# Modulated attention layer followed by a routed mixture-of-experts feed-forward block

A Trainium2 kernel in raw Bass, and a series of changes to it. Each change is traced through the code, then its result is given.

The kernel builds one list of events, `plan`, and every engine walks that list in the same order, issuing only its own part of each event. Most matrix products run on the tensor engine as three matmuls over high and low float32r parts (`mm3`); for a hidden chunk the scalar engine writes the activated high part and the vector engine subtracts it to get the low part. In the feed-forward phase each batch takes `NC + 1` = 21 chunks, and `w2` and `acc` follow `w1` by `LAG` chunks. Counting semaphores order the engines: `mf`, `mh` and `me` follow the shared PSUM banks by event number, `s_f1`, `s_gh` and `s_gl` follow the hidden chunks, and `s_o` and `s_ac` follow the expert sums in `PT`. Buffers allocated after the `att` stack closes reuse the attention buffers' SBUF columns.

## The inputs

The reference program's inputs, by name, type and shape:

~~~text
L0_attn_x: float32 [4, 512, 256]
L0_attn_W_K: float32 [16, 128, 256]
L0_attn_W_Q: float32 [16, 128, 256]
L0_attn_W_V: float32 [16, 128, 256]
L0_attn_W_O: float32 [256, 2048]
L0_ffn_down_w: float32 [256, 128]
L0_ffn_down_b: float32 [128]
L0_ffn_up_w: float32 [128, 256]
L0_ffn_up_b: float32 [256]
L0_ffn_router_w: float32 [256, 8]
L0_ffn_router_b: float32 [8]
L0_ffn_shared_w1: float32 [128, 128]
L0_ffn_shared_b1: float32 [128]
L0_ffn_shared_w2: float32 [128, 128]
L0_ffn_shared_b2: float32 [128]
L0_ffn_core_w: float32 [256, 256]
L0_ffn_core_b: float32 [256]
L0_ffn_e0_w1: float32 [128, 128]
L0_ffn_e0_b1: float32 [128]
L0_ffn_e0_w2: float32 [128, 128]
L0_ffn_e0_b2: float32 [128]
L0_ffn_e1_w1: float32 [128, 256]
L0_ffn_e1_b1: float32 [256]
L0_ffn_e1_w2: float32 [256, 128]
L0_ffn_e1_b2: float32 [128]
L0_ffn_e2_w1: float32 [128, 384]
L0_ffn_e2_b1: float32 [384]
L0_ffn_e2_w2: float32 [384, 128]
L0_ffn_e2_b2: float32 [128]
L0_ffn_e3_w1: float32 [128, 512]
L0_ffn_e3_b1: float32 [512]
L0_ffn_e3_w2: float32 [512, 128]
L0_ffn_e3_b2: float32 [128]
L0_ffn_e4_w1: float32 [128, 128]
L0_ffn_e4_b1: float32 [128]
L0_ffn_e4_w2: float32 [128, 128]
L0_ffn_e4_b2: float32 [128]
L0_ffn_e5_w1: float32 [128, 256]
L0_ffn_e5_b1: float32 [256]
L0_ffn_e5_w2: float32 [256, 128]
L0_ffn_e5_b2: float32 [128]
L0_ffn_e6_w1: float32 [128, 384]
L0_ffn_e6_b1: float32 [384]
L0_ffn_e6_w2: float32 [384, 128]
L0_ffn_e6_b2: float32 [128]
L0_ffn_e7_w1: float32 [128, 512]
L0_ffn_e7_b1: float32 [512]
L0_ffn_e7_w2: float32 [512, 128]
L0_ffn_e7_b2: float32 [128]
L0_c: float32 [4, 256]
L0_wmod: float32 [256, 1536]
~~~

## The kernel

This version passes the check below. Parts that the changes do not touch are left out, as marked.

~~~python
from contextlib import ExitStack
import concourse.bass as bass
from concourse import mybir
F32 = mybir.dt.float32
F32R = mybir.dt.float32r
U32 = mybir.dt.uint32
ALU = mybir.AluOpType
ACT = mybir.ActivationFunctionType
AX = mybir.AxisListType
B, S, D, H, DH = 4, 512, 256, 16, 128
NU = B * H
NG = 4
HID = [128, 256, 384, 512, 128, 256, 384, 512]
NC = sum(HID) // 128
ORDER = [3, 2, 0, 1, 4, 5, 6, 7]
PLACE = [n for n, e in enumerate(ORDER) for _ in range(HID[e] // 128)]
LAG = 4
FIRST_ACC = 6
EULER = 2.718281828459045
WARM = 60, 16, 12
INV = 1.0 / float(DH) ** 0.5
BIG = 3.0e38
F_W1, F_DOWN, F_CORE, F_SH1, F_SH2, F_UP, F_RT = 0, 2560, 2816, 3328, 3456, 3584, 3840
F_END = 3856
W2_END = NC * 128
C_ID, C_MASK, C_EXM, C_IOTA, C_COST, C_RB, C_ONE, C_END = 0, 128, 640, 800, 808, 816, 824, 832
B_DOWN, B_SH1, B_B1, B_SH2, B_END = 0, 1, 2, 22, 23
P_OFF = [0, 128, 384, 768]
S_AT = [(1, 0), (2, 256), (1, 128), (0, 0)]
S_ORDER = [(1, [0, 2]), (0, [3]), (2, [1])]
T_BLK = [(0, 4), (4, 3), (8, 2), (7, 1)]
def unit(u):
    return u // 16, (u % 16) // 4, u % 4
# ... lines 34 to 36 left out
    def put(where, i, *events):
        where.setdefault(i, []).extend(events)
# ... lines 39 to 73 left out
        def add(*events):
            for ev in events:
                plan.append(ev)
                if steps and ev[0] in ("S", "q", "wo", "z", "v"):
                    plan.extend(steps.pop(0))
# ... lines 79 to 89 left out
             ("rs", 0, 2), ("pt", u - 1), ("ra",), ("wx", u // 2 - 2, 1), ("b1",), ("dn", 0), ("z", u - 2)]
    return plan + [("norm", u), ("ty", u), ("tr", u), ("z", u - 1), ("ld", 22)]
def ffn_plan():
    last = NU // 2 - 1
    at = {}
    def put(t, j, *events):
        at.setdefault((t, j), []).extend(events)
    put(0, 0, ("rs", 0, 3), ("rs", 0, 4), ("rs", 0, 5))
    put(0, 1, ("wo", last - 1, 0), ("rs", 0, 6), ("rs", 0, 7))
    put(0, 2, ("wo", last - 1, 1), ("rs", 0, 8), ("rs", 0, 9))
    put(0, 3, ("wh", 21))
    put(0, 4, ("rs", 0, 10), ("rs", 0, 11), ("rs", 0, 12))
    put(0, 5, ("rs", 0, 13), ("rs", 0, 14), ("pt", NU - 1))
    put(0, 6, ("wh", 22))
    put(0, 7, ("z", NU - 1))
    put(0, 8, ("wt", 0), ("wl", 0), ("wl", 1), ("wl", 2), ("st", 6, 0), ("st", 6, 1))
    put(0, 9, ("wo", last, 0), ("st", 6, 2), ("st", 6, 3))
    put(0, 10, ("wo", last, 1), ("wl", 3), ("nm", 6, 0))
    put(0, 11, ("nm", 6, 1), ("d0", 0))
    put(0, 12, ("d0", 1))
    put(0, 13, ("dn", 1), ("h2", 2, 0), ("d0", 2))
    put(0, 15, ("h2", 2, 1))
    for k, j in enumerate((14, 15, 15, 16)):
        put(0, j, ("st", 7, k))
    put(0, 17, ("nm", 7, 0), ("dta", 0))
    put(0, 18, ("nm", 7, 1), ("dta", 1))
    put(0, 19, ("dta", 2), ("xb", 0))
    put(0, 20, ("h2", 3, 0))
    put(1, 0, ("dt",))
    put(1, 4, ("h2", 3, 1))
    put(1, 5, ("D", 0))
    put(1, 6, ("hs", 0, 0))
    put(1, 8, ("gx", 0, 0), ("hs", 0, 1))
    put(1, 10, ("gx", 0, 1))
    for b, n in ((1, 5), (2, 23), (3, 44)):
        def at_(i, *events):
            put(*divmod(i, NC + 1), *events)
        at_(n, ("r", b))
        at_(n + 1, ("rs", b, 1), ("rs", b, 2))
        for c in range(4):
            at_(n + 2 + c, ("rp", b, c))
        late = (8, 8, 8, 9, 11, 11, 11, 14, 14, 14, 15, 15) if b == 1 else (8, 8, 8, 11, 14, 14, 14, 17, 17, 17, 18, 18)
        for k, m in enumerate(late, 3):
            at_(n + m, ("rs", b, k))
        at_(n + (21 if b > 1 else 17), ("wt", b))
    for t in range(1, B):
        late = 3 * (t == 1)
        put(t, 3, ("D", t))
        put(t, 6 + late // 3, ("o", t - 1))
        put(t, 8 + late, ("up", t - 1, 0))
        put(t, 9 + late, ("hs", t, 0))
        put(t, 10 + late, ("up", t - 1, 1))
        put(t, 11 + late, ("gx", t, 0), ("hs", t, 1))
        put(t, 13 + late, ("gx", t, 1))
        if t + 1 < B:
            put(t, 17, ("dn", t + 1))
            put(t, 19, ("xb", t))
    put(B - 1, 18, ("xb", B - 1))
    chunks = B * (NC + 1)
    plan, later = [], []
    for n in range(chunks + LAG + 1):
        m = n - LAG
        if 0 <= m < chunks and EXP_OF(m) != EXP_OF(m + 1) and EXP_OF(m) != (0, 1) or m == FIRST_ACC:
            t, e = EXP_OF(m) if m != FIRST_ACC else (0, 1)
            plan.append(("acc", t, e))
            if e and 8 * t + e + 3 < 8 * B:
                later.append(8 * t + e + 3)
        while later and ("wt", later[0] // 8) in plan and ("wl", 3) in plan:
            plan.append(("wl", later.pop(0)))
        if n < chunks:
            plan.append(("w1", n))
        if LAG <= n < chunks + LAG:
            plan.append(("w2", m))
        plan += at.get(divmod(n, NC + 1), [])
    plan += [("ug", B - 1, 0), ("ug", B - 1, 1), ("o", B - 1), ("up", B - 1, 0), ("up", B - 1, 1)]
    return plan
def EXP_OF(n):
    t, j = divmod(n, NC + 1)
    return t, (0 if j == 0 else 1 + PLACE[j - 1])
MISC = {"h": True, "q": True, "k": True, "v": True, "z": True, "wo": False, "h2": True, "r": False,
        "dn": True, "up": False, "wt": False, "D": False, "mg": False, "ms": False, "dt": False}
BY_V = (0, 1, 21, 22)
ACT_NM = ((0, 1), (1, 0), (1, 1))
OWN = [("acc", B - 1, 8)]
def build(nc, x, ct, wmod, wat, wfa, wfb, cst, bcol, b2, ub, cb, out, scr, scw):
    attention = attention_plan()
    plan = attention + ffn_plan()
    use, rd, last_of, bank_no, used_before = {}, {}, {}, {}, {}
    for n, ev in enumerate(plan):
        if ev[0] in MISC:
            use[ev] = len(use)
            free = range(5 if n < len(attention) else 2)
            bank_no[ev] = min(free, key=lambda k: use[last_of[k]] if k in last_of else -1)
            used_before[ev] = last_of.get(bank_no[ev])
            last_of[bank_no[ev]] = ev
            if MISC[ev[0]]:
                rd[ev] = len(rd)
    accs = [ev for ev in plan if ev[0] in ("acc",)]
    acc_no = {ev[1:]: n for n, ev in enumerate(accs)}
    last_chunk = {}
    first_chunk = {}
# ... lines 191 to 193 left out
    with ExitStack() as ctx:
        def sb(name, cols, dt=F32, parts=128):
            return ctx.enter_context(nc.sbuf_tensor(name, [parts, cols], dt))
        def sem(name):
            return ctx.enter_context(nc.semaphore(name))
        hh, hl = sb("hh", 4096, F32R), sb("hl", 4096, F32R)
        W = [sb("W0", 8192, F32R), sb("W1", 8192, F32R)]
        X = sb("X", 4096)
# ... lines 202 to 225 left out
        with ExitStack() as att:
            def sa(name, cols, dt=F32):
                return att.enter_context(nc.sbuf_tensor(name, [128, cols], dt))
            qk = sa("qk", 2048, F32R)
            PB = sa("PB", 1280)
            pt0 = sa("pth0", 1280, F32R), sa("ptl0", 1280, F32R)
            vh, vl = sa("vh", 2048, F32R), sa("vl", 2048, F32R)
            pt1 = sa("pth1", 1280, F32R), sa("ptl1", 1280, F32R)
            pth, ptl = [pt0[0], pt1[0]], [pt0[1], pt1[1]]
            zt = sa("zt", 2048, F32R)
        ur = sb("ur", 2048, F32R)
        Gr = sb("Gr", 4096, F32R)
        G4h = sb("G4h", 512, F32R)
        gob = sb("gob", 256)
        ol, oh = sb("ol", 512, F32R), sb("oh", 512, F32R)
        wgw, G4l = sb("wgw", 512, F32R), sb("G4l", 512, F32R)
        prod = sb("prod", 1024)
        gxh, gxl = sb("gxh", 2048, F32R), sb("gxl", 2048, F32R)
        PS = [ctx.enter_context(nc.psum_tensor(f"S{n}", [128, 512], F32)) for n in range(3)]
        PT = [ctx.enter_context(nc.psum_tensor(f"T{n}", [128, 512], F32)) for n in range(2)]
        M = [ctx.enter_context(nc.psum_tensor(f"M{n}", [128, 512], F32)) for n in range(3)]
        HID_AT = PS + M[2:]
        ident = cc[:, C_ID:C_ID + 128]
        Yt = gab[:, 1024:2304]
        mask = cc[:, C_MASK:C_MASK + 512]
        s_x = [sem(f"s_x{b}") for b in range(B)]
        s_xh, s_nb = sem("s_xh"), sem("s_nb")
        s_ct, s_wm, s_wm2, s_c, s_b, s_bc, s_g, s_gb = (sem(n) for n in ("s_ct", "s_wm", "s_wm2", "s_c", "s_b", "s_bc", "s_g", "s_gb"))
        s_st = [sem("s_st0"), sem("s_st1")]
        s_wh, s_wl, s_wd, s_w1 = sem("s_wh"), sem("s_wl"), sem("s_wd"), sem("s_w1")
        s_sil, s_mod, s_mc, s_gr, s_gd = (sem(n) for n in ("s_sil", "s_mod", "s_mc", "s_gr", "s_gd"))
# ... lines 257 to 275 left out
        def bank(ev):
            return (M + PT)[bank_no[ev]]
        def hi_done(eng, n):
            eng.wait_ge(s_w1, 1) if n == 1 else eng.wait_ge(s_wh, n + (n == 0))
        def lo_done(eng, n):
            if n in BY_V:
                eng.wait_ge(s_wd, 1 + BY_V.index(n))
            else:
                eng.wait_ge(s_wl, n - 1)
        def hT(b, k):
            s = slice(b * 1024 + k * 512, b * 1024 + k * 512 + 512)
            return hh[:, s], hl[:, s]
        def hTc(b, k, c):
            s = slice(b * 1024 + k * 512 + c * 128, b * 1024 + k * 512 + c * 128 + 128)
            return hh[:, s], hl[:, s]
        def wt(slot, at, n):
            return W[slot][:, at:at + n], W[slot][:, 4096 + at:4096 + at + n]
        def z_half(u, c2):
            e = u % 2
            return 2 * e + c2 if u // 2 % 2 == 0 else e + 2 * c2
        def zs(u):
            if u == NU - 2:
                both = ur[:, 1024:2048].rearrange("p (s a n) -> p s a n", s=2, a=2)
                return both[:, :, 0], both[:, :, 1]
            n, m = z_half(u, 0), z_half(u, 1)
            both = zt[:].rearrange("p (s a n) -> p s a n", s=4, a=2)[:, n:m + 1:m - n]
            return both[:, :, 0], both[:, :, 1]
        def zc(u, c2, c):
            if u == NU - 2:
                o = 1024 + c2 * 512 + 128 * c
                return ur[:, o:o + 128], ur[:, o + 256:o + 384]
            o = z_half(u, c2) * 512 + 128 * c
            return zt[:, o:o + 128], zt[:, o + 256:o + 384]
        def P_blocks(i, j0, n):
            a = P_OFF[i] + 128 * j0
            return PB[:, a:a + 128 * n].rearrange("p (j s c) -> p j c s", s=32, c=4)
        def Y_blocks(k, n):
            return Yt.rearrange("p (c k r) -> p k c r", c=4, k=10)[:, k:k + 3 * n - 2:3]
        def pt_block(t, j):
            k, n = T_BLK[j]
            return t[:].rearrange("p (b k r) -> p k b r", b=4, k=10)[:, k:k + n]
        def u_at(t):
            o = (t % 2) * 1024
            return ur[:, o:o + 512], ur[:, o + 512:o + 1024]
        def gx_at(t, k):
            o = (t % 2) * 1024 + k * 512
            return gxh[:, o:o + 512], gxl[:, o:o + 512]
        def acc_at(t):
            return stage[:, 1024 + (t % 2) * 512:1536 + (t % 2) * 512]
        def Gs(n):
            k = (n + 2) % 5
            if k == 4:
                return G4h[:], G4l[:]
            return Gr[:, k * 1024:k * 1024 + 512], Gr[:, k * 1024 + 512:k * 1024 + 1024]
        def wb_at(i):
            o = (i % 4 > 1) * 512
            return (gab if i % 4 in (0, 3) else tmp)[:, o:o + 512]
        def wT(t):
            return rows_r[0:96, (t % 2) * 512:512 + (t % 2) * 512]
        def wF(t):
            return fb[0:8, 0:512]
        def xn_at(ev):
            return stage[:, 0:1024] if ev[:2] in (("h2", 2), ("h2", 3)) else tmp[:]
        def lane(pair, a, n):
            return pair[0][:, a:a + n], pair[1][:, a:a + n]
        def piece(n):
            if n < 16:
                return wat[n // 4][:, (n % 4) * 1024:(n % 4) * 1024 + 1024], (n // 4) % 2, (n % 4) * 1024, 1024
            if n < 20:
                a = (n - 16) * 1024
                w = min(1024, F_END - a)
                return wfa[:, a:a + w], 0, a, w
            a = (n - 20) * 1024
            w = min(1024, W2_END - a)
            return wfb[:, a:a + w], 1, a, w
        def piece_after(n):
            if n < 8:
                return None
            if n < 20:
                return ("wo", 8 * (n // 4) - 9, 1)
            return (("q", NU - 1), ("k", NU - 1), ("v", NU // 2 - 1, 1))[n - 20]
# ... lines 357 to 359 left out
        def _(sp):
            def load(n):
                src, _, _, w = piece(n)
                sp.dma_start(stage[:, (n % 2) * 1024:(n % 2) * 1024 + w], src).then_inc(s_st[n % 2], 16)
            def load_x(b):
                sp.dma_start(X[:, b * 1024:b * 1024 + 1024], x[:, b * 1024:b * 1024 + 1024]).then_inc(s_x[b], 16)
            for n, done in enumerate((s_x[0], s_xh)):
                sp.dma_start(X[:, 512 * n:512 * n + 512], x[:, 512 * n:512 * n + 512]).then_inc(done, 16)
            sp.dma_start(cc[:, 0:128], cst[:, 0:128]).then_inc(s_id, 16)
            sp.dma_start(PB[:, 0:1024], wmod[:, 0:1024]).then_inc(s_wm, 16)
            load(0)
            load(1)
            sp.dma_start(cc[:, 128:], cst[:, 128:]).then_inc(s_c, 16)
            load_x(1)
            sp.dma_start(X[:, 2048:4096], wmod[:, 1024:3072]).then_inc(s_wm2, 16)
            for ev in plan:
                if ev[0] == "ms":
                    sp.wait_ge(mf, use[ev] + 1)
                    load_x(2)
                    load_x(3)
                elif ev[0] == "ld":
                    n = ev[1]
                    lo_done(sp, n - 2)
                    load(n)
                elif ev[0] == "wt":
                    t = ev[1]
                    sp.wait_ge(me, use[ev] + 1)
                    sp.dma_start(scw[8 * t:8 * t + 8, :], wF(t)).then_inc(s_ws[t], 16)
                elif ev[0] == "wl":
                    i = ev[1]
                    sp.wait_ge(s_ws[i // 8], 16)
                    if i in (0, 3):
                        sp.wait_ge(me, use[("wo", NU // 2 - 5 + 4 * (i == 3), 1)] + 1)
                    elif i < 3:
                        sp.wait_ge(mf, use[("h2", 1, 1)] + 1)
                    else:
                        sp.wait_ge(s_ac, acc_no[divmod(i - 4, 8)[0], (i - 4) % 8 + 1] + 1)
                    row = i // 8 * 8 + ORDER[i % 8]
                    sp.dma_start(wb_at(i), scw[row:row + 1, :].broadcast_to([128, 512])).then_inc(s_wb[i % 4], 16)
                elif ev[0] == "tr":
                    u = ev[1]
                    sp.wait_ge(s_ty, u + 1)
                    if u >= 2:
                        sp.wait_ge(mf, use[("z", u - 2)] + 1)
                    for b in range(4):
                        src = Yt[32 * b:32 * b + 32, :].rearrange("p (c n) -> p c n", c=4)
                        sp.dma_start(ptl[u % 2][:, 320 * b:320 * b + 320].bitcast(F32), src).then_inc(s_pt[u % 2], 16)
                elif ev == ("z", NU - 1):
                    sp.wait_ge(s_gd, 32)
                    sp.wait_ge(s_pt[1], 64 * (NU // 2))
                    flat = scr[1].rearrange("(o b) n -> o (b n)", o=1)
                    sp.dma_start(gab[:, 1024:2048], flat.broadcast_to([128, 1024])).then_inc(s_gb, 16)
                elif ev[0] == "up" and (ev[2] == 1 or ev[1] == B - 1):
                    _, t, c = ev
                    sp.wait_ge(s_fin, 2 * t + c + 1)
                    s = slice(t * 1024 + 512 * c * (t == B - 1), t * 1024 + 512 * (c + 1))
                    sp.dma_start(out[:, s], X[:, s]).then_inc(s_out, 16)
            sp.wait_ge(s_out, 16 * (B + 1))
        @block.gpsimd
        def _(pool):
            pool.memset(rs[:, 12:16], -0.5).then_inc(s_mh, 1)
            pool.memset(ebase[:], float(EULER)).then_inc(s_mh, 1)
            pool.dma_start(bc[:], bcol).then_inc(s_bc, 16)
# ... lines 423 to 428 left out
            for ev in plan:
                if ev[0] == "st" and ev[2] == 3:
                    if ln_no == 0:
                        pool.wait_ge(s_mh, 2)
                    pool.wait_ge(s_ve, ln_no + 1)
                    pool.tensor_tensor(rs[:, 4:8], rs[:, 0:4], rs[:, 12:16], ALU.pow).then_inc(s_r0, 1)
                    ln_no += 1
                if ev[0] == "mg":
                    rg, g1, g2 = fb[0:4, 0:512], gab[0:4, 0:512], gab[0:4, 512:1024]
                    pool.wait_ge(s_ob, 2)
                    pool.wait_ge(me, use[ev] + 1)
                    pool.tensor_scalar(g2, rg, 0.0, 0.5, ALU.is_ge, ALU.subtract).then_inc(s_gr, 1)
                    pool.wait_ge(s_gr, 1)
                    pool.tensor_tensor(g1, rg, g2, ALU.mult).then_inc(s_gr, 1)
                    pool.wait_ge(s_gr, 2)
                    pool.tensor_scalar(g1, g1, 0.125, 4.0, ALU.max, ALU.mult).then_inc(s_gr, 1)
# ... lines 445 to 519 left out
        def _(act):
            act.dma_start(sil[:, 0:8], ct).then_inc(s_ct, 16)
            def exps(u, ns):
                for n in ns:
                    bk, chunks = S_ORDER[n]
                    act.wait_ge(s_M, 3 * u + n + 1)
                    if u > 0 and n == 0:
                        act.wait_ge(s_ty, u)
                    for i in chunks:
                        w = 128 * (i + 1)
                        a = S_AT[i][1]
                        ins = act.activation(PB[:, P_OFF[i]:P_OFF[i] + w], PS[bk][:, a:a + w], ACT.Exp,
                                             bias=nb[:, i:i + 1], scale=-1.0, accum_out=sm[:, i:i + 1])
                    ins.then_inc(s_E, 1)
            for ev in plan:
# ... lines 535 to 538 left out
                elif kind == "b1":
                    act.wait_ge(s_bc, 16)
                    act.activation(g0[:, 0:20], bc[:, B_B1:B_B1 + 20], ACT.Gelu).then_inc(s_g0, 1)
                elif kind == "wh" and ev[1] != 1:
                    n = ev[1]
                    _, slot, a, w = piece(n)
                    act.wait_ge(s_st[n % 2], 16 * (n // 2 + 1))
                    if piece_after(n):
                        act.wait_ge(mf, use[piece_after(n)] + 1)
                    act.copy(wt(slot, a, w)[0], stage[:, (n % 2) * 1024:(n % 2) * 1024 + w]).then_inc(s_wh, 1)
                elif kind == "nm" and ev[1:] in ACT_NM:
                    _, n, k = ev
# ... lines 551 to 559 left out
                elif kind in ("h", "h2"):
# ... lines 561 to 566 left out
                    scale = modt[:, o + 8 + 4 * k + b:o + 9 + 4 * k + b]
                    act.activation(hT(b, k)[0], bank(ev)[:], ACT.Identity, bias=bias, scale=scale).then_inc(mh, 1)
                    act.activation(bank(ev)[:], bank(ev)[:], ACT.Identity, bias=bias, scale=scale).then_inc(s_v, 1)
                elif kind == "norm":
                    u = ev[1]
# ... lines 572 to 602 left out
                elif kind == "dn":
# ... lines 604 to 607 left out
                    act.activation(u_at(t)[0], bank(ev)[:], ACT.Gelu,
                                   bias=bc[:, B_DOWN:B_DOWN + 1]).then_inc(mh, 1)
                    act.activation(bank(ev)[:], bank(ev)[:], ACT.Gelu,
                                   bias=bc[:, B_DOWN:B_DOWN + 1]).then_inc(s_v, 1)
                elif kind == "gx":
                    _, t, k = ev
                    act.wait_ge(s_xl, 2 * t + k)
                    if t >= 2:
                        act.wait_ge(mf, use[("up", t - 2, 1)] + 1)
                    act.wait_ge(s_hs, 2 * t + k + 1)
                    act.activation(stage[:, 512:1024], stage[:, 0:512], ACT.Gelu).then_inc(s_v, 1)
                    act.activation(gx_at(t, k)[0], stage[:, 0:512], ACT.Gelu).then_inc(s_xg, 1)
                elif kind == "w1":
                    n = ev[1]
                    t, j = divmod(n, NC + 1)
                    bias = bc[:, B_SH1:B_SH1 + 1] if j == 0 else bc[:, B_B1 + j - 1:B_B1 + j]
                    if n == 3:
                        act.wait_ge(s_ty, NU)
                    act.wait_ge(s_f1, n + 1)
                    act.activation(Gs(n)[0], HID_AT[n % 4][:], ACT.Gelu, bias=bias).then_inc(s_gh, 1)
                    act.activation(HID_AT[n % 4][:], HID_AT[n % 4][:], ACT.Gelu, bias=bias).then_inc(s_v, 1)
        @block.tensor
        def _(pe):
            def mm3(o, lhs, rhs, start, stop, **kw):
                pe.matmul(o, lhs[0], rhs[0], start=start, stop=False, **kw)
                pe.matmul(o, lhs[0], rhs[1], start=False, stop=False, **kw)
                return pe.matmul(o, lhs[1], rhs[0], start=False, stop=stop, **kw)
            pe.wait_ge(s_z, 1)
            def warm(n):
                for _ in range(n):
                    pe.matmul(PT[0][:, 0:128], Dz[:], Dz[:], start=True, stop=True)
            warm(WARM[0])
            ln_no = 0
            for ev in plan:
# ... lines 642 to 718 left out
                elif kind == "z":
# ... lines 720 to 725 left out
                    else:
                        pe.wait_ge(s_pl, 2 * u + 2 - 2 * (u > NU - 2))
                    for j in range(4):
                        ins = mm3(o[:, 128 * j:512], (vh[:, va + 256 * j:va + 256 * j + 128],
# ... lines 730 to 743 left out
                elif kind == "r":
                    b = ev[1]
                    lo_done(pe, 19)
                    pe.wait_ge(me, use[("h2", b, 1)] + 1)
                    both = W[0][:].rearrange("p (a n) -> p a n", a=2)
                    for c in range(4):
# ... lines 750 to 755 left out
                elif kind == "dn":
                    t = ev[1]
                    lo_done(pe, 19)
                    pe.wait_ge(me, use[("h2", t, 1)] + 1)
                    for k in range(2):
                        ins = mm3(o[:], wt(0, F_DOWN + 128 * k, 128), hT(t, k), k == 0, k == 1)
                    ins.then_inc(mf, 1)
                elif kind == "w1":
                    n = ev[1]
                    t, j = divmod(n, NC + 1)
                    if j == 0:
                        pe.wait_ge(me, use[("dn", t)] + 1)
                    if n >= 4:
                        pe.wait_ge(s_gl, n - 3)
                    elif n == 3:
                        pe.wait_ge(me, use[last_of[2]] + 1)
                    else:
                        pe.wait_ge(s_E, 3 * NU)
                    a = F_SH1 if j == 0 else F_W1 + 128 * (j - 1)
                    mm3(HID_AT[n % 4][:], wt(0, a, 128), u_at(t), True, True).then_inc(s_f1, 1)
                elif kind == "w2":
                    n = ev[1]
                    t, j = divmod(n, NC + 1)
                    X_ = acc_no[EXP_OF(n)]
                    first, last = first_chunk[EXP_OF(n)] == n, last_chunk[EXP_OF(n)] == n
                    pe.wait_ge(s_gl, n + 1)
                    if t == 0 and j and (j - 1) % 8 == 0:
                        lo_done(pe, 20 + (j - 1) // 8)
                    if first:
                        pe.wait_ge(s_ac, X_ - 1) if X_ >= 2 else pe.wait_ge(me, use[last_of[3 + X_]] + 1)
                    w = wt(0, F_SH2, 128) if j == 0 else wt(1, 128 * (j - 1), 128)
                    ins = mm3(PT[X_ % 2][:], w, Gs(n), first, last)
# ... lines 788 to 801 left out
                elif kind == "dt":
                    pe.wait_ge(s_dc, 1)
                    pe.matmul(o[0:8, 256:384], cc[0:48, C_ONE:C_ONE + 8], bx[:], start=True, stop=True).then_inc(mf, 1)
                elif kind == "wt":
                    t = ev[1]
# ... lines 807 to 811 left out
                elif kind == "D":
                    t = ev[1]
                    pe.wait_ge(me, use[("wt", t)] + 1)
                    pe.wait_ge(me, use[("dt",)] + 1)
                    pe.matmul(o[:], Dm[:], wT(t), start=True, stop=True).then_inc(mf, 1)
                elif kind == "ug":
                    _, t, c2 = ev
                    o = bank(("up", t, c2))
                    pe.wait_ge(me, use[used_before[("up", t, c2)]] + 1)
                    pe.wait_ge(s_xl, 2 * t + 2)
                    for c in range(2):
# ... lines 823 to 826 left out
                elif kind == "up":
                    _, t, c2 = ev
                    pe.wait_ge(s_xl, 2 * t + 2)
                    for c in range(2):
                        cx = 2 * c2 + c
                        oo = o[:, 256 * c:256 * c + 256]
                        for k in range(2 if t < B - 1 else 0):
                            mm3(oo, lane(gx_at(t, k), 128 * cx, 128), wt(0, F_CORE + 256 * k, 256), k == 0, False)
                        pe.wait_ge(s_oc, t + 1 + (c2 if t == B - 1 else 0))
                        ins = mm3(oo, lane((oh, ol), 128 * cx, 128), wt(0, F_UP, 256), False, c == 1 or t < B - 1)
                    ins.then_inc(mf, 1)
        @block.vector
        def _(v):
            chain = [0]
            s_l = ctx.enter_context(nc.semaphore("s_l"))
            def link(ins):
                chain[0] += 1
                ins.then_inc(s_l, 1)
                v.wait_ge(s_l, chain[0])
            def bcast(ap, shape):
                return ap.broadcast_to(shape)
            def per(ap):
                return bcast(ap.rearrange("p (a n) -> p a n", n=1), [128, 4, 8])
            def router(ev, b, k):
                L, e0, pr = rt[:, 0:32], rt[:, 32:64], rt[:, 64:96]
                L3, e3, pr3 = (a.rearrange("p (a n) -> p a n", a=4) for a in (L, e0, pr))
                mx = rt[:, 96:100]
                ee, ga_, gb_ = rt[:, 168:172], rt[:, 172:176], rt[:, 176:180]
                rb, co, io = (cc[:, a:a + 8].rearrange("p (a n) -> p a n", a=1) for a in (C_RB, C_COST, C_IOTA))
                io4 = bcast(io, [128, 4, 8])
                top = [rt[:, 128 + 8 * c:136 + 8 * c] for c in range(4)]
                if k == 0:
                    v.wait_ge(mf, use[ev] + 1)
                    if b:
                        v.wait_ge(s_rt, 15 * b)
                    o = bank(ev)[:, 0:64].rearrange("p (a n) -> p a n", a=4)
                    link(v.tensor_tensor(L3, o[:, :, 0:8], bcast(rb, [128, 4, 8]), ALU.add))
                    v.tensor_tensor(L3, L3, o[:, :, 8:16], ALU.add).then_inc(me, 1)
                    v.wait_ge(me, use[ev] + 1)
                    return v.tensor_tensor(L3, L3, bcast(co, [128, 4, 8]), ALU.subtract)
                if k == 1:
                    return v.tensor_reduce(mx, L3, AX.X, ALU.max)
                if k == 2:
                    return v.tensor_tensor(e3, L3, per(mx), ALU.subtract)
                if k == 3:
                    v.wait_ge(s_le, 5 * b) if b else v.wait_ge(s_ra, 1)
                    return v.tensor_reduce(mx, pr3, AX.X, ALU.add)
                if k == 4:
                    return v.reciprocal(mx, mx)
                if k == 5:
                    return v.tensor_tensor(pr3, pr3, per(mx), ALU.mult)
                if k == 6:
                    for c in range(4):
                        ins = v.max(top[c], pr[:, 8 * c:8 * c + 8])
                    return ins
                if k == 7:
                    for c in range(4):
                        ins = v.max_index(ru[:, 8 * c:8 * c + 8], top[c], pr[:, 8 * c:8 * c + 8])
                    return ins
                if k == 8:
                    return v.tensor_copy(L, ru[:])
                if k == 9:
                    return v.tensor_tensor(rt[:, 160:164], rt[:, 129:160:8], rt[:, 128:160:8], ALU.subtract)
                if k == 10:
                    v.wait_ge(s_le, 5 * b + 1)
                    return v.tensor_scalar(ga_, ee, 1.0, None, ALU.add)
                if k == 11:
                    return v.reciprocal(ga_, ga_)
                if k == 12:
                    v.tensor_tensor(e3, io4, per(L[:, 0:32:8]), ALU.is_equal)
                    v.tensor_tensor(pr3, io4, per(L[:, 1:32:8]), ALU.is_equal)
                    return v.tensor_tensor(gb_, ga_, ee, ALU.mult)
                if k == 13:
                    v.tensor_tensor(e3, e3, per(ga_), ALU.mult)
                    return v.tensor_tensor(pr3, pr3, per(gb_), ALU.mult)
                w = wg[:, 32 * b:32 * b + 32]
                link(v.tensor_tensor(w.rearrange("p (a n) -> p a n", a=4), e3, pr3, ALU.add))
                w4 = w.rearrange("p (c a n) -> p c a n", c=4, a=1)
                o4 = wgw[:, 0:384].rearrange("p (c a n) -> p c a n", c=4, a=3)
                if b:
                    v.wait_ge(mf, use[("wt", b - 1)] + 1)
                link(v.tensor_copy(o4[:, :, 0:2, 0:8], w4.broadcast_to([128, 4, 2, 8])))
                return v.tensor_tensor(o4[:, :, 2:3, 0:8], w4, o4[:, :, 0:1, 0:8].bitcast(F32), ALU.subtract)
            def silu():
                v.wait_ge(s_ct, 16)
                v.wait_ge(s_sil, 1)
                link(v.tensor_scalar(sil[:, 16:24], sil[:, 8:16], 1.0, None, ALU.add))
                link(v.reciprocal(sil[:, 16:24], sil[:, 16:24]))
                v.tensor_tensor(sil[:, 16:24], sil[:, 16:24], sil[:, 0:8], ALU.mult).then_inc(s_sil, 1)
            xv = 0
            for ev in plan:
# ... lines 918 to 944 left out
                elif kind == "st":
                    _, n, k = ev
                    b = n % B
                    if k == 0:
                        if n < B:
                            v.wait_ge(s_x[b], 16)
                        else:
                            v.wait_ge(s_y, 2 * (25 + 2 * b) + 2)
                        if n:
                            v.wait_ge(s_xn, 2 * n)
# ... lines 955 to 965 left out
                    else:
                        v.wait_ge(s_st_, 3 * n + 3)
                        v.tensor_scalar(rs[:, 0:4], mv[:, 1:8:2], 1e-5, None, ALU.add).then_inc(s_ve, 1)
                elif kind == "nb":
                    n = ev[1]
                    v.wait_ge(s_r0, n + 1)
                    v.scalar_tensor_tensor(out=rs[:, 8:12], in0=mv[:, 0:8:2], scalar=-1.0, in1=rs[:, 4:8],
                                           op0=ALU.mult, op1=ALU.mult).then_inc(s_nb, 1)
                elif kind == "nm" and ev[1:] not in ACT_NM:
                    _, n, k = ev
# ... lines 976 to 987 left out
                elif kind in ("h", "h2"):
# ... lines 989 to 991 left out
                    v.wait_ge(mh, rd[ev] + 1)
                    v.wait_ge(s_v, xv)
                    v.tensor_tensor(lo, bank(ev)[:], hi.bitcast(F32), ALU.subtract).then_inc(me, 1)
                elif kind in ("q", "k", "v", "z"):
                    v.wait_ge(mh, rd[ev] + 1)
# ... lines 997 to 1006 left out
                    src = bank(ev)[:].rearrange("p (s n) -> p s n", s=2) if kind == "z" else bank(ev)[:]
                    v.tensor_tensor(lo, src, hi.bitcast(F32), ALU.subtract).then_inc(me, 1)
                    if ev == ("z", NU - 3):
                        v.tensor_scalar(wgw[:, 0:384], cc[:, 0:384], 0.0, None, ALU.mult)
# ... lines 1011 to 1042 left out
                elif ev == ("pt", NU - 2):
                    for c in range(2):
                        s = slice(640 * c, 640 * c + 640)
                        v.wait_ge(s_ph, 2 * NU - 3 + c)
                        v.tensor_tensor(ptl[0][:, s], ptl[0][:, s].bitcast(F32), pth[0][:, s].bitcast(F32),
                                        ALU.subtract).then_inc(s_pv, 1)
                elif kind == "wo":
                    _, p, c2 = ev
                    b = unit(2 * p)[1]
                    v.wait_ge(mf, use[ev] + 1)
                    if p:
                        v.wait_ge(s_y, 2 * p + c2 - 1)
                    if p == 0:
                        v.wait_ge(s_g, 16)
                    if p == NU // 2 - 1:
                        v.wait_ge(s_ws[0], 16)
                    ga = gab[:, b * 256:b * 256 + 256].rearrange("p (a n) -> p a n", a=1)
                    v.tensor_tensor(fb[:, c2 * 512:c2 * 512 + 512].rearrange("p (a n) -> p a n", a=2),
                                    bank(ev)[:].rearrange("p (a n) -> p a n", a=2), bcast(ga, [128, 2, 256]),
                                    ALU.mult).then_inc(me, 1)
                elif kind in ("r", "rs"):
                    b, k = ev[1], (0 if kind == "r" else ev[2])
                    if k:
                        v.wait_ge(s_rt, 15 * b + k)
                    router(ev, b, k).then_inc(s_rt, 1)
                elif kind == "d0":
                    k = ev[1]
                    gz = g0[:, 20:180].rearrange("p (a n) -> p a n", n=8)
                    z3 = g0z[:].rearrange("p (a n) -> p a n", n=16)
                    if k == 0:
                        v.wait_ge(s_g0, 1)
                        a = g0[:, 0:20].rearrange("p (a n) -> p a n", n=1)
                        ex = cc[:, C_EXM:C_EXM + 160].rearrange("p (a n) -> p a n", n=8)
                        v.tensor_tensor(gz, ex, bcast(a, [128, 20, 8]), ALU.mult).then_inc(s_d0, 1)
                    elif k == 1:
                        v.wait_ge(s_d0, 1)
                        v.tensor_copy(z3[:, :, 0:8], gz).then_inc(s_d0, 1)
                    else:
                        v.wait_ge(s_d0, 2)
                        v.tensor_tensor(z3[:, :, 8:16], gz, z3[:, :, 0:8].bitcast(F32), ALU.subtract).then_inc(s_gz, 1)
                elif kind == "dta" and ev[1] == 2:
                    o = bank(("dt",))
# ... lines 1085 to 1088 left out
                elif kind == "dt":
                    o = bank(ev)
                    v.wait_ge(mf, use[ev] + 1)
                    link(v.tensor_copy(Dm[0:8, :], o[0:8, 256:384]))
                    v.tensor_copy(Dm[64:72, :], o[0:8, 256:384])
                    v.tensor_tensor(Dm[32:40, :], o[0:8, 256:384], Dm[0:8, :].bitcast(F32), ALU.subtract).then_inc(me, 1)
                elif kind == "wt":
                    v.wait_ge(mf, use[ev] + 1)
                    if ev[1] == 0:
                        v.wait_ge(s_y, 2 * (NU // 2 - 2) + 1)
                    else:
                        v.wait_ge(s_ws[ev[1] - 1], 16)
                    if ev[1] >= 2:
                        v.wait_ge(mf, use[("D", ev[1] - 2)] + 1)
                        v.wait_ge(s_fin, 2 * ev[1] - 3)
                    o = bank(ev)
                    link(v.tensor_copy(wT(ev[1]), o[0:96, :]))
                    v.tensor_tensor(wF(ev[1]), o[0:8, :], wT(ev[1])[64:72, :].bitcast(F32), ALU.add).then_inc(me, 1)
                elif kind == "D":
                    t = ev[1]
                    if t == 0:
                        v.wait_ge(s_pa, 8)
                        v.wait_ge(mf, use[ev] + 1)
                        v.tensor_tensor(acc_at(t), acc_at(t), bank(ev)[:], ALU.add).then_inc(me, 1)
                    else:
                        v.wait_ge(mf, use[ev] + 1)
                        if t >= 2:
                            v.wait_ge(s_oc, t - 1)
                        v.tensor_scalar(acc_at(t), bank(ev)[:], bc[:, B_SH2:B_SH2 + 1], None, ALU.add).then_inc(me, 1)
                elif kind == "acc" and ev not in OWN:
                    _, t, e = ev
                    n = acc_no[(t, e)]
                    v.wait_ge(s_o, n + 1)
                    if e == 0:
# ... lines 1123 to 1126 left out
                        else:
                            v.wait_ge(me, use[("D", t)] + 1)
                            v.scalar_tensor_tensor(out=acc_at(t), in0=PT[n % 2][:], scalar=0.1, in1=acc_at(t),
                                                   op0=ALU.mult, op1=ALU.add).then_inc(s_ac, 1)
                    else:
                        i = 8 * t + e - 1
# ... lines 1133 to 1135 left out
                        v.tensor_tensor(prod[:, (i % 2) * 512:(i % 2) * 512 + 512], PT[n % 2][:], wb_at(i),
                                        ALU.mult).then_inc(s_ac, 1)
                elif kind == "o" and ev[1] == B - 1:
                    t, i = B - 1, 8 * B - 1
# ... lines 1140 to 1151 left out
                elif kind == "o":
# ... lines 1153 to 1158 left out
                    link(v.tensor_copy(oh[:], acc_at(t)))
                    v.tensor_tensor(ol[:], acc_at(t), oh[:].bitcast(F32), ALU.subtract).then_inc(s_oc, 1)
                elif kind == "dn":
                    v.wait_ge(mh, rd[ev] + 1)
                    xv += 1
                    v.wait_ge(s_v, xv)
                    hi, lo = u_at(ev[1])
                    v.tensor_tensor(lo, bank(ev)[:], hi.bitcast(F32), ALU.subtract).then_inc(me, 1)
                elif kind == "gx":
                    _, t, k = ev
                    xv += 1
                    v.wait_ge(s_xg, 2 * t + k + 1)
                    v.wait_ge(s_v, xv)
                    hi, lo = gx_at(t, k)
                    v.tensor_tensor(lo, stage[:, 512:1024], hi.bitcast(F32), ALU.subtract).then_inc(s_xl, 1)
                elif kind == "w1":
                    n = ev[1]
                    xv += 1
                    v.wait_ge(s_gh, n + 1)
                    v.wait_ge(s_v, xv)
                    hi, lo = Gs(n)
                    v.tensor_tensor(lo, HID_AT[n % 4][:], hi.bitcast(F32), ALU.subtract).then_inc(s_gl, 1)
                elif kind == "up":
                    _, t, c2 = ev
                    v.wait_ge(mf, use[ev] + 1)
                    if c2 == 0 and t < B - 1:
                        v.wait_ge(s_ws[t + 1], 16)
                    if t:
                        v.wait_ge(s_fin, 2 * t - 1 + c2)
                    elif c2 == 0:
                        v.wait_ge(s_gb, 16)
                    fbuf = fb[:, 512 * c2:512 * c2 + 512]
                    f = fbuf.rearrange("p (a n) -> p a n", a=2)
                    g = gab[:, 1024 + t * 256:1280 + t * 256].rearrange("p (a n) -> p a n", a=1)
                    v.tensor_tensor(f, bank(ev)[:].rearrange("p (a n) -> p a n", a=2), bcast(g, [128, 2, 256]),
                                    ALU.mult).then_inc(me, 1)
                    if t == B - 1:
                        v.wait_ge(me, use[ev] + 1)
                        v.wait_ge(s_xb, 2 * t + 2)
                        y = X[:, t * 1024 + c2 * 512:t * 1024 + c2 * 512 + 512]
                        v.tensor_tensor(y, y, fbuf, ALU.add).then_inc(s_fin, 1)
def kernel(**inputs):
    import numpy as np
    import concourse.bacc as bacc
    from concourse.bass_utils import run_bass_kernel_spmd
    A = {k: np.asarray(v) for k, v in inputs.items()}
    f = "L0_ffn_"
    def rowsplit(w):
        k = w.shape[0] // 128
        return w.reshape(k, 128, -1).transpose(1, 0, 2).reshape(128, -1)
    def perhead(w):
        return w.reshape(4, 4, 128, 2, 128).transpose(0, 4, 3, 1, 2).reshape(4, 128, 1024)
# ... lines 1211 to 1228 left out
    cst[32:48, C_ONE:C_ONE + 8] = np.tile(np.eye(8), (2, 1))
# ... lines 1230 to 1241 left out
    for name, a in ins.items():
        arrays["in_" + name] = np.ascontiguousarray(a)
        aps[name] = nc.dram_tensor("in_" + name, a.shape, F32, kind="ExternalInput").ap()
    out = nc.dram_tensor("out_0", (128, 4096), F32, kind="ExternalOutput").ap()
    scr = nc.dram_tensor("scr", (2, 4, 256), F32, kind="Internal").ap()
    scw = nc.dram_tensor("scw", (8 * B, 512), F32, kind="Internal").ap()
# ... lines 1248 to 1252 left out
~~~

## The check

Each version is built for the chip and then run in the instruction-level simulator with its race detector on. The run must end, and the outputs must be finite and agree with the reference within bounds. A version can fail by a data race (a PSUM bank conflict among them), a semaphore race, a deadlock, NaN or inf, wrong values, a read of memory that it has not written, or a refusal by the build. The simulator fills memory that was never written with NaN and refuses most reads of bytes that still belong to an earlier tile.

## Change 1, to the kernel above

~~~diff
--- before.py
+++ after.py
@@ -128,13 +128,13 @@
         at_(n + 1, ("rs", b, 1), ("rs", b, 2))
         for c in range(4):
             at_(n + 2 + c, ("rp", b, c))
-        late = (8, 8, 8, 9, 11, 11, 11, 14, 14, 14, 15, 15) if b == 1 else (8, 8, 8, 11, 14, 14, 14, 17, 17, 17, 18, 18)
+        late = (8, 8, 8, 9, 11, 11, 11, 14, 14, 14, 14, 15) if b == 1 else (8, 8, 8, 11, 13, 13, 13, 16, 16, 16, 17, 17)
         for k, m in enumerate(late, 3):
             at_(n + m, ("rs", b, k))
-        at_(n + (21 if b > 1 else 17), ("wt", b))
+        at_(n + (20 if b > 1 else 16), ("wt", b))
     for t in range(1, B):
         late = 3 * (t == 1)
-        put(t, 3, ("D", t))
+        put(t, 2, ("D", t))
         put(t, 6 + late // 3, ("o", t - 1))
         put(t, 8 + late, ("up", t - 1, 0))
         put(t, 9 + late, ("hs", t, 0))
@@ -149,8 +149,13 @@
     plan, later = [], []
     for n in range(chunks + LAG + 1):
         m = n - LAG
-        if 0 <= m < chunks and EXP_OF(m) != EXP_OF(m + 1) and EXP_OF(m) != (0, 1) or m == FIRST_ACC:
-            t, e = EXP_OF(m) if m != FIRST_ACC else (0, 1)
+        ends = EXP_OF(m) if 0 <= m < chunks and EXP_OF(m) != EXP_OF(m + 1) else None
+        if m == FIRST_ACC + 1:
+            ends = (0, 1)
+        elif ends == (0, 1):
+            ends = None
+        two = [ends, (0, 2)] if m == FIRST_ACC + 1 and EXP_OF(m) != EXP_OF(m + 1) else [ends]
+        for t, e in [p for p in two if p]:
             plan.append(("acc", t, e))
             if e and 8 * t + e + 3 < 8 * B:
                 later.append(8 * t + e + 3)
~~~

The change schedules late router steps, `wt` and `D` up to one chunk earlier, and emits `("acc", 0, 1)` one chunk later, directly before `("acc", 0, 2)`. Two things are to be checked: whether `acc_at(t)` is free and `("wt", t)` finished when `("D", t)` runs, and whether `acc_no`, `s_ac` and the two `PT` banks still agree when the two `acc` events run back to back.

With 21 chunks a batch, `("wt", t)` now stands at chunks 21, 43 and 64 and `("D", t)` at 23, 44 and 65. On `pe`, D follows `pe.wait_ge(me, use[("wt", t)] + 1)`, and the vector engine raises that count only after the linked copy into `wT(t)`. Router step 14 stands at chunks 20, 40 and 61, ahead of each `wt`. `acc_at(t)` alternates two 512-column slices of `stage`, from column 1024 on. For t = 2 and 3 the vector engine waits for `s_oc` at 1 and 2, raised by `("o", 0)` at chunk 28 and `("o", 1)` at 48, earlier in its own queue. Batch 1's slice last held piece 21, split at chunk 3.

At `m` = 7 `ends` becomes (0, 1) and `two` adds (0, 2), so `acc_no` stays 0, 1, 2 and the sums use `PT[0]`, `PT[1]`, `PT[0]`. Chunk 8 refills `PT[1]` in pass 12 and needs `s_ac` at 2, which `("acc", 0, 1)` supplies in pass 11. The second `acc` needs `s_o` at 3 from `w2` of chunk 7, which needs only `s_gl` at 8, raised in pass 7. None of these waits points backwards.

Verdict: it passes the check.

Result: the version passed the check.

## Change 2, to the kernel above

~~~diff
--- before.py
+++ after.py
@@ -14,7 +14,7 @@
 NC = sum(HID) // 128
 ORDER = [3, 2, 0, 1, 4, 5, 6, 7]
 PLACE = [n for n, e in enumerate(ORDER) for _ in range(HID[e] // 128)]
-LAG = 4
+LAG = 3
 FIRST_ACC = 6
 EULER = 2.718281828459045
 WARM = 60, 16, 12
@@ -96,8 +96,7 @@
         at.setdefault((t, j), []).extend(events)
     put(0, 0, ("rs", 0, 3), ("rs", 0, 4), ("rs", 0, 5))
     put(0, 1, ("wo", last - 1, 0), ("rs", 0, 6), ("rs", 0, 7))
-    put(0, 2, ("wo", last - 1, 1), ("rs", 0, 8), ("rs", 0, 9))
-    put(0, 3, ("wh", 21))
+    put(0, 2, ("wo", last - 1, 1), ("rs", 0, 8), ("rs", 0, 9), ("wh", 21))
     put(0, 4, ("rs", 0, 10), ("rs", 0, 11), ("rs", 0, 12))
     put(0, 5, ("rs", 0, 13), ("rs", 0, 14), ("pt", NU - 1))
     put(0, 6, ("wh", 22))
~~~

The change lowers `LAG` from 4 to 3, so `w2` and `acc` come one chunk sooner, and moves `("wh", 21)` one chunk earlier. Two things are to be checked: whether the vector engine reaches `("D", t)` before the `("acc", t, 0)` that waits on `me` for it, and whether piece 21 has been read from `stage` before `("acc", 0, 0)` writes `acc_at(0)`.

Chunk 21 is (1, 0), a group of its own, so `("acc", 1, 0)` is emitted when `m` is 21. With `LAG = 3` that is pass 24, at its head, before `("w1", 24)`. `put(t, 3, ("D", t))` files `("D", 1)` under (1, 3), which is also pass 24, and `plan += at.get(divmod(n, NC + 1), [])` appends it at the tail.

The vector engine therefore meets `acc` first and stops at `v.wait_ge(me, use[("D", t)] + 1)`. Only two router steps of batch 2 stand before D in that tail, and neither raises `me`, so the count is exactly one short. The missing increment sits on `v.tensor_scalar(acc_at(t), bank(ev)[:], bc[:, B_SH2:B_SH2 + 1], None, ALU.add)`, behind the wait in the same in-order queue. The tensor engine can raise `mf` for D, but not `me`.

Piece 21 is safe: `BY_V` lists it, so the vector engine splits it at the tail of pass 2, before `("acc", 0, 0)` at the head of pass 3, which waits for `s_wd` at 3, raised by that split. The vector engine waits for itself, and chunk 24's `s_gl` increment behind it never comes.

Verdict: it deadlocks.

Result: the version deadlocked.

~~~text
DeadlockException: Deadlock detected!
simulate(): machine quiescent with 14 timeline(s) still parked — deadlock:
  Core 0: DVE waits for an instruction of its own.
  Core 0: DVE is stuck at I-11927 (TensorScalarPtr, kernel.py:1128): me (Sem127) is 345 and must be >= 346. DVE I-11936 (TensorScalarPtr, kernel.py:1116) would add 1, but comes 5 instructions after this wait, on the same engine; 17 more instructions would add to it.
  Core 0: PL is stuck at I-1170 (TensorTensor, kernel.py:466): s_rt (Sem163) is 31 and must be >= 33. DVE I-11932 (TensorReduc
~~~

## Change 3, on top of change 1

~~~diff
--- before.py
+++ after.py
@@ -14,7 +14,7 @@
 NC = sum(HID) // 128
 ORDER = [3, 2, 0, 1, 4, 5, 6, 7]
 PLACE = [n for n, e in enumerate(ORDER) for _ in range(HID[e] // 128)]
-LAG = 4
+LAG = 3
 FIRST_ACC = 6
 EULER = 2.718281828459045
 WARM = 60, 16, 12
@@ -96,13 +96,11 @@
         at.setdefault((t, j), []).extend(events)
     put(0, 0, ("rs", 0, 3), ("rs", 0, 4), ("rs", 0, 5))
     put(0, 1, ("wo", last - 1, 0), ("rs", 0, 6), ("rs", 0, 7))
-    put(0, 2, ("wo", last - 1, 1), ("rs", 0, 8), ("rs", 0, 9))
-    put(0, 3, ("wh", 21))
+    put(0, 2, ("wo", last - 1, 1), ("rs", 0, 8), ("rs", 0, 9), ("wh", 21))
     put(0, 4, ("rs", 0, 10), ("rs", 0, 11), ("rs", 0, 12))
     put(0, 5, ("rs", 0, 13), ("rs", 0, 14), ("pt", NU - 1))
     put(0, 6, ("wh", 22))
-    put(0, 7, ("z", NU - 1))
-    put(0, 8, ("wt", 0), ("wl", 0), ("wl", 1), ("wl", 2), ("st", 6, 0), ("st", 6, 1))
+    put(0, 8, ("wt", 0), ("wl", 0), ("wl", 1), ("wl", 2), ("z", NU - 1), ("st", 6, 0), ("st", 6, 1))
     put(0, 9, ("wo", last, 0), ("st", 6, 2), ("st", 6, 3))
     put(0, 10, ("wo", last, 1), ("wl", 3), ("nm", 6, 0))
     put(0, 11, ("nm", 6, 1), ("d0", 0))
@@ -116,11 +114,11 @@
     put(0, 19, ("dta", 2), ("xb", 0))
     put(0, 20, ("h2", 3, 0))
     put(1, 0, ("dt",))
-    put(1, 4, ("h2", 3, 1))
-    put(1, 5, ("D", 0))
-    put(1, 6, ("hs", 0, 0))
-    put(1, 8, ("gx", 0, 0), ("hs", 0, 1))
-    put(1, 10, ("gx", 0, 1))
+    put(1, 3, ("h2", 3, 1))
+    put(1, 4, ("D", 0))
+    put(1, 5, ("hs", 0, 0))
+    put(1, 7, ("gx", 0, 0), ("hs", 0, 1))
+    put(1, 9, ("gx", 0, 1))
     for b, n in ((1, 5), (2, 23), (3, 44)):
         def at_(i, *events):
             put(*divmod(i, NC + 1), *events)
@@ -183,7 +181,7 @@
     for n, ev in enumerate(plan):
         if ev[0] in MISC:
             use[ev] = len(use)
-            free = range(5 if n < len(attention) else 2)
+            free = range(5 if n < len(attention) else 3)
             bank_no[ev] = min(free, key=lambda k: use[last_of[k]] if k in last_of else -1)
             used_before[ev] = last_of.get(bank_no[ev])
             last_of[bank_no[ev]] = ev
@@ -240,16 +238,16 @@
             zt = sa("zt", 2048, F32R)
         ur = sb("ur", 2048, F32R)
         Gr = sb("Gr", 4096, F32R)
-        G4h = sb("G4h", 512, F32R)
+        wf = sb("wf", 1024)
         gob = sb("gob", 256)
-        ol, oh = sb("ol", 512, F32R), sb("oh", 512, F32R)
-        wgw, G4l = sb("wgw", 512, F32R), sb("G4l", 512, F32R)
+        ol = sb("ol", 512, F32R)
+        wgw = sb("wgw", 512, F32R)
+        oh = sb("oh", 512, F32R)
         prod = sb("prod", 1024)
         gxh, gxl = sb("gxh", 2048, F32R), sb("gxl", 2048, F32R)
         PS = [ctx.enter_context(nc.psum_tensor(f"S{n}", [128, 512], F32)) for n in range(3)]
         PT = [ctx.enter_context(nc.psum_tensor(f"T{n}", [128, 512], F32)) for n in range(2)]
         M = [ctx.enter_context(nc.psum_tensor(f"M{n}", [128, 512], F32)) for n in range(3)]
-        HID_AT = PS + M[2:]
         ident = cc[:, C_ID:C_ID + 128]
         Yt = gab[:, 1024:2304]
         mask = cc[:, C_MASK:C_MASK + 512]
@@ -328,17 +326,15 @@
         def acc_at(t):
             return stage[:, 1024 + (t % 2) * 512:1536 + (t % 2) * 512]
         def Gs(n):
-            k = (n + 2) % 5
-            if k == 4:
-                return G4h[:], G4l[:]
-            return Gr[:, k * 1024:k * 1024 + 512], Gr[:, k * 1024 + 512:k * 1024 + 1024]
+            o = (n + 2) % 4 * 1024
+            return Gr[:, o:o + 512], Gr[:, o + 512:o + 1024]
         def wb_at(i):
             o = (i % 4 > 1) * 512
             return (gab if i % 4 in (0, 3) else tmp)[:, o:o + 512]
         def wT(t):
             return rows_r[0:96, (t % 2) * 512:512 + (t % 2) * 512]
         def wF(t):
-            return fb[0:8, 0:512]
+            return wf[0:8, (t % 2) * 512:512 + (t % 2) * 512]
         def xn_at(ev):
             return stage[:, 0:1024] if ev[:2] in (("h2", 2), ("h2", 3)) else tmp[:]
         def lane(pair, a, n):
@@ -626,11 +622,11 @@
                     n = ev[1]
                     t, j = divmod(n, NC + 1)
                     bias = bc[:, B_SH1:B_SH1 + 1] if j == 0 else bc[:, B_B1 + j - 1:B_B1 + j]
-                    if n == 3:
+                    if n == 2:
                         act.wait_ge(s_ty, NU)
                     act.wait_ge(s_f1, n + 1)
-                    act.activation(Gs(n)[0], HID_AT[n % 4][:], ACT.Gelu, bias=bias).then_inc(s_gh, 1)
-                    act.activation(HID_AT[n % 4][:], HID_AT[n % 4][:], ACT.Gelu, bias=bias).then_inc(s_v, 1)
+                    act.activation(Gs(n)[0], PS[n % 3][:], ACT.Gelu, bias=bias).then_inc(s_gh, 1)
+                    act.activation(PS[n % 3][:], PS[n % 3][:], ACT.Gelu, bias=bias).then_inc(s_v, 1)
         @block.tensor
         def _(pe):
             def mm3(o, lhs, rhs, start, stop, **kw):
@@ -770,14 +766,12 @@
                     t, j = divmod(n, NC + 1)
                     if j == 0:
                         pe.wait_ge(me, use[("dn", t)] + 1)
-                    if n >= 4:
-                        pe.wait_ge(s_gl, n - 3)
-                    elif n == 3:
-                        pe.wait_ge(me, use[last_of[2]] + 1)
+                    if n >= 3:
+                        pe.wait_ge(s_gl, n - 2)
                     else:
                         pe.wait_ge(s_E, 3 * NU)
                     a = F_SH1 if j == 0 else F_W1 + 128 * (j - 1)
-                    mm3(HID_AT[n % 4][:], wt(0, a, 128), u_at(t), True, True).then_inc(s_f1, 1)
+                    mm3(PS[n % 3][:], wt(0, a, 128), u_at(t), True, True).then_inc(s_f1, 1)
                 elif kind == "w2":
                     n = ev[1]
                     t, j = divmod(n, NC + 1)
@@ -1182,12 +1176,10 @@
                     v.wait_ge(s_gh, n + 1)
                     v.wait_ge(s_v, xv)
                     hi, lo = Gs(n)
-                    v.tensor_tensor(lo, HID_AT[n % 4][:], hi.bitcast(F32), ALU.subtract).then_inc(s_gl, 1)
+                    v.tensor_tensor(lo, PS[n % 3][:], hi.bitcast(F32), ALU.subtract).then_inc(s_gl, 1)
                 elif kind == "up":
                     _, t, c2 = ev
                     v.wait_ge(mf, use[ev] + 1)
-                    if c2 == 0 and t < B - 1:
-                        v.wait_ge(s_ws[t + 1], 16)
                     if t:
                         v.wait_ge(s_fin, 2 * t - 1 + c2)
                     elif c2 == 0:
~~~

The change sets `LAG` to 3, uses three hidden banks, four `Gs` slots and three FFN `MISC` banks, moves `wF` from `fb` into a new `wf`, and reorders events. Two things are to be checked: whether `wf[0:8, 0:512]` avoids the `vh` bytes that `("z", NU - 1)` reads after `("wt", 0)`, and whether `w2` has read each `Gs` slot before `w1` refills it.

The `att` buffers before `vh` take 2048 + 1280 + 2560 = 5888 columns, and `wf` follows `ur` and `Gr` at 6144. `wF(0)` thus covers `vh` columns 256–767. A unit reads four 128-column blocks 256 apart, so a pair fills 1024 columns; unit 63 is in pair 31, the odd half, 1024–2047. The write of `wgw`, on `vl` columns 0–383, right after unit 61 fits this. `wF(0)` lies in pair 30's half, already used up. `wF(1)` reaches column 1279, but `("wt", 1)` is at chunk 21, after the vector engine's `mh` wait for unit 63 at chunk 8.

`w2` of chunk n runs in pass n + 3, and `w1` of chunk n + 4, the next user of its slot, in pass n + 4. The Trainium skill's TensorE page says matmuls complete in program order, so `s_f1` at n + 5 proves the slot read; `act` waits for it, and the vector engine for `s_gh` at n + 5. Bank `PS[n % 3]` is refilled after `s_gl` reaches n - 2. For t = 1, 2 and 3, `("D", t)` ends pass 21t + 2, ahead of `("acc", t, 0)` in pass 21t + 3.

Verdict: it passes the check.

Result: the version passed the check.

## Change 4, on top of change 3

~~~diff
--- before.py
+++ after.py
@@ -238,12 +238,11 @@
             zt = sa("zt", 2048, F32R)
         ur = sb("ur", 2048, F32R)
         Gr = sb("Gr", 4096, F32R)
+        gob = sb("gob", 256)
+        ol, oh = sb("ol", 512, F32R), sb("oh", 512, F32R)
+        prod = sb("prod", 1024)
+        wgw = sb("wgw", 512, F32R)
         wf = sb("wf", 1024)
-        gob = sb("gob", 256)
-        ol = sb("ol", 512, F32R)
-        wgw = sb("wgw", 512, F32R)
-        oh = sb("oh", 512, F32R)
-        prod = sb("prod", 1024)
         gxh, gxl = sb("gxh", 2048, F32R), sb("gxl", 2048, F32R)
         PS = [ctx.enter_context(nc.psum_tensor(f"S{n}", [128, 512], F32)) for n in range(3)]
         PT = [ctx.enter_context(nc.psum_tensor(f"T{n}", [128, 512], F32)) for n in range(2)]
@@ -1053,8 +1052,6 @@
                         v.wait_ge(s_y, 2 * p + c2 - 1)
                     if p == 0:
                         v.wait_ge(s_g, 16)
-                    if p == NU // 2 - 1:
-                        v.wait_ge(s_ws[0], 16)
                     ga = gab[:, b * 256:b * 256 + 256].rearrange("p (a n) -> p a n", a=1)
                     v.tensor_tensor(fb[:, c2 * 512:c2 * 512 + 512].rearrange("p (a n) -> p a n", a=2),
                                     bank(ev)[:].rearrange("p (a n) -> p a n", a=2), bcast(ga, [128, 2, 256]),
@@ -1094,12 +1091,10 @@
                 elif kind == "wt":
                     v.wait_ge(mf, use[ev] + 1)
                     if ev[1] == 0:
-                        v.wait_ge(s_y, 2 * (NU // 2 - 2) + 1)
-                    else:
-                        v.wait_ge(s_ws[ev[1] - 1], 16)
-                    if ev[1] >= 2:
+                        v.wait_ge(s_gd, 32)
+                    elif ev[1] >= 2:
+                        v.wait_ge(s_ws[ev[1] - 2], 16)
                         v.wait_ge(mf, use[("D", ev[1] - 2)] + 1)
-                        v.wait_ge(s_fin, 2 * ev[1] - 3)
                     o = bank(ev)
                     link(v.tensor_copy(wT(ev[1]), o[0:96, :]))
                     v.tensor_tensor(wF(ev[1]), o[0:8, :], wT(ev[1])[64:72, :].bitcast(F32), ALU.add).then_inc(me, 1)
~~~

The change reorders the buffers placed after `Gr`, so that `wf` follows `wgw`, and replaces or drops waits on `s_ws`, `s_y` and `s_fin` in `wo` and `wt`. Two things are to be checked: whether `wF(0)` lies clear of the `vl` bytes that `("z", NU - 1)` reads after `("wt", 0)`, and whether the remaining waits keep each half of `wf` until its DMA has read it.

`vl` begins 2048 + 1280 + 2560 + 2048 = 7936 columns into the reused space. Ahead of `wf` now stand `ur`, `Gr`, `gob`, `ol`, `oh`, `prod` and `wgw`: 2048 + 4096 + 256 + 512 + 512 + 1024 + 512 = 8960. `wF(0)` therefore covers `vl` columns 1024–1535 on partitions 0–7. Unit 63 belongs to pair 31, the odd half of `vl`, and reads four 128-column blocks 256 apart from there, two of them within those 512 columns.

In chunk 8 the plan has `("wt", 0)` before `("z", NU - 1)`. The vector engine's `v.wait_ge(mf, use[ev] + 1)` covers the tensor engine only through `wt` itself, `s_gd` concerns `scr`, and `link` is the vector engine's own chain. Its wait that covers unit 63, on `mh`, comes after the write to `wf`.

The halves of `wf` are kept: `("wt", 2)` and `("wt", 3)` wait for `s_ws[0]` and `s_ws[1]` at 16. But the write of `wF(0)` and unit 63's read of `vl` are unordered, and the matmul can take expert weights for values.

Verdict: it fails with a data race.

Result: the version failed with a data race.

~~~text
RaceCondition: Single-core race (core 0)
WRITE(wf) without proper synchronization with prior op READ(vl) which is PE instruction #4048, but this WRITE is only synchronized with PE instructions through #4045.
Prior Instruction I-8376 :  PE Matmult out=[dt.float32@M2_set:[[512, 128], [1, 512]]] in=[dt.float32r@pth1_set:[[1280, 128], [32, 4], [320, 4], [1, 32]], dt.float32r@vl_set+1152:[[2048, 128], [1, 128]]] start_tensor_calc=False stop_tensor_calc=False tile_size=(128, 128) tile_position=(0, 0) 
Current Instruction I-11718 : DVE TensorTensor wait:S[s_l]>=8 out=[dt.float32@wf_set:[[1024, 8], [1, 512]]] in=[dt.float32@M1_set:[[512, 8], [1, 512]], dt.float32@rows_set+65536:[[1024, 8], [1, 512]]] op=AluOpType.add  update:S[me]++1
~~~
